# Transformer layer: layer norm, rotary attention and gated SiLU feed-forward

A Trainium2 kernel in raw Bass, and a series of changes to it. Each change is traced through the code, then its result is given.

The first phase walks the tokens in blocks of four 128-row tiles: it normalises them, forms rotated q and k split into a high and a low fp16 part, stores these in `qk_dram`, and runs the gated feed-forward into `y_dram`. The second phase walks `HEADS * TILES` tile steps and some more to drain. For each tile PE computes scores for a row maximum in banks 0 to 3 and DVE reduces them; once per head Pool splits the negated maxima into three fp16 parts; PE then repeats each tile's scores with that stabiliser, ACT takes the exponential, and PE weighs v in bank 7. The quotients are then projected and added to the stored rows. Each engine has its own instruction stream, and hand-counted semaphores order them; loop bodies add `SLOTS * i` or `UNROLL * i` terms to the counts.

## The inputs

The reference program's inputs, by name, type and shape:

~~~text
L0_attn_x: float32 [4, 2048, 256]
L0_attn_w_qkv: float32 [768, 256]
L0_attn_w_out: float32 [256, 256]
L0_ffn_w_gate: int32 [768, 256]
L0_ffn_w_up: int32 [768, 256]
L0_ffn_w_down: int32 [256, 768]
~~~

## The kernel

This version passes the check below. Parts that the changes do not touch are left out, as marked.

~~~python
from contextlib import ExitStack
import concourse.bass as bass
from concourse import mybir
F32 = mybir.dt.float32
BF16 = mybir.dt.bfloat16
F16 = mybir.dt.float16
I32 = mybir.dt.int32
ALU = mybir.AluOpType
ACT = mybir.ActivationFunctionType
AX = mybir.AxisListType
RMAX = bass.bass_isa.ReduceOp.max
P = 128
DH = 16
BANK = 512
TILES = 16
BLK = 4
PARTS = 2
Q_PART = [0, 1, 0]
K_PART = [0, 0, 1]
ROWS = len(Q_PART) * DH
HALF = 64
STAB_PARTS = 3
STAB_STEPS = 5
QK_LOADS = 2 * (2 + 2)
SLOTS = 4
LAG = 3
RING = 3
Y_BUFS = 8
UNROLL = SLOTS * TILES
PRODUCTS = [(0, 0), (0, 1), (1, 0)]
EXACT_PRODUCTS = [(0, 0), (1, 0)]
EPS = 1e-5
QUANT_SCALE = 1.0 / 127.0
X_SCALE = 2.0 ** 11
QK_SCALE = 2.0 ** 3
STAB_ONE = 2.0 ** 15
W_SCALE = 2.0 ** 13
H_SCALE = 2.0 ** 10
EXACT_INT = 2.0 ** 11
EXPONENT = 0x7F800000
TWO_EXPONENTS = float(254 << 23)
def layer_program(nc, x, w_qkv, w_out, w_gate, w_up, w_down, cos_tab, sin_tab, ident_in, out, y_dram, qk_dram, inv_dram):
    TOKENS, D = x.shape
    HID = w_gate.shape[0]
    H = D // DH
    KT = D // P
    HT = HID // P
    NT = TOKENS // P
    NBLK = NT // BLK
    HEADS = (TOKENS // (TILES * P)) * H
    SCALE = float(DH) ** -0.5
# ... lines 52 to 56 left out
    def sb(stack, name, shape, dt=F32):
        return stack.enter_context(nc.sbuf_tensor(name, shape, dt))
    def sem(name):
        return keep.enter_context(nc.semaphore(name))
    PAIRS = BLK + HT
    PAIR_BANK = [6, 4, 2, 6, 4, 2, 6, 4, 2, 4]
    DOWN_BANK = [6, 7, 2, 3]
    H_BUFS = 4
    PREFIX = 3
    LN_STEPS = 5 + 3 * 4
    N_STAGED = 2 * KT
# ... lines 68 to 74 left out
    WCOLS = 3 * KT * D + 2 * KT * HID
# ... lines 76 to 83 left out
    NROW = 3 * D // P + 2 * HT
# ... lines 85 to 132 left out
        n0 += n
    n16 = NROW * D // 2
    nat16 = v_space[:, n0:n0 + 2 * n16].bitcast(F16).rearrange("p (a t c) -> p a t c", a=2, c=D)
    n0 += 2 * n16
    wdT32 = nat["dT"]
    sa.close()
    sB = ExitStack()
    q_op = sb(sB, "q_op", [P, SLOTS, TILES * P], F16)
    k_op = sb(sB, "k_op", [P, SLOTS, TILES * P], F16)
    probs = sb(sB, "probs", [P, 2, TILES * P])
    v_op = sb(sB, "v_op", [P, 2, TILES, 32])
    row_max = sb(sB, "row_max", [P, 2, TILES, 2])
    neg_max = sb(sB, "neg_max", [P, TILES])
    neg_rem = sb(sB, "neg_rem", [P, TILES])
    neg_unit = sb(sB, "neg_unit", [P, TILES])
    zero = sb(sB, "zero", [P, TILES])
    unit = sb(sB, "unit", [P, TILES])
    stab = sb(sB, "stab", [P, P // TILES, TILES], F16)
    stabT = sb(sB, "stabT", [STAB_PARTS * TILES, P], F16)
    acc_sb = sb(sB, "acc_sb", [P, 2, BANK])
    sums = sb(sB, "sums", [P, TILES])
    inv_sum = sb(sB, "inv_sum", [P, TILES])
    inv_rows = sb(sB, "inv_rows", [P, BANK])
    oT_first = sb(sB, "oT_first", [P, KT, TILES * P])
    y_in = sb(sB, "y_in", [P, Y_BUFS, BLK, D])
    sB.close()
    def oT_of(n):
        if n == 0:
            return oT_first[:, :, :]
        return v_space[:, (n - 1) * TILES * D:n * TILES * D].rearrange("p (k n) -> p k n", k=KT)
    psum = keep.enter_context(nc.psum_tensor("psum", [P, 8 * BANK], F32))
    def bank(n, cols=BANK):
        return psum[:, n * BANK:n * BANK + cols]
    wqkv_loaded = sem("wqkv_loaded")
# ... lines 167 to 202 left out
    staged_out = sem("staged_out")
    down_full = sem("down_full")
    y_ready = sem("y_ready")
    y_out = sem("y_out")
    b_const = sem("b_const")
    qk_loaded = [sem(f"qk_loaded{s}") for s in range(SLOTS)]
    stab_loaded = sem("stab_loaded")
    s1_full = sem("s1_full")
    s1_used = sem("s1_used")
    s2_full = sem("s2_full")
    s2_used = sem("s2_used")
    pv_done = sem("pv_done")
    acc_saved = sem("acc_saved")
    v_ready = sem("v_ready")
    max_ready = sem("max_ready")
    stab_step = sem("stab_step")
    sums_moved = sem("sums_moved")
    sum_inv = sem("sum_inv")
    inv_stored = sem("inv_stored")
    inv_spread = sem("inv_spread")
    o_ready = sem("o_ready")
    o_placed = sem("o_placed")
    proj_full = sem("proj_full")
    yin_loaded = [sem(f"yin_loaded{b}") for b in range(Y_BUFS)]
    res_ready = sem("res_ready")
    res_out = [sem(f"res_out{b}") for b in range(Y_BUFS)]
    wt_blocks = [(a, r0 + j, k) for a in range(2) for r0, n in ((0, 3 * D // P), (3 * D // P, HT), (3 * D // P + HT, HT))
                 for k in range(KT) for j in range(n)]
    WG = len(wt_blocks) // 8
    N1 = HEADS * TILES
    FIRST2 = TILES + LAG
    STAB_AT = TILES + 1
    SAVE_AT = FIRST2 + TILES + 1
    INV_AT = SAVE_AT + 6
    STEPS_B = N1 + (INV_AT - TILES) + 1
    STAB_ITEMS = 2
    HEAD_ITEMS = 4 * TILES + STAB_ITEMS
    assert HEAD_ITEMS % RING == 0
    PRO = INV_AT
    BODIES = (N1 - PRO) // UNROLL
    def head_of(g, at):
        h, r = divmod(g - at, TILES)
        return h if r == 0 and 0 <= h < HEADS else None
    def sequence_of(h):
        n = h >> (H.bit_length() - 1)
        if not isinstance(h, int):
            n.max_val = HEADS // H - 1
        return n
    def before(g, at):
        return min(max((g - at + TILES - 1) // TILES, 0), HEADS)
    def items_before(g):
        return 4 * min(max(g - FIRST2, 0), N1) + STAB_ITEMS * before(g, STAB_AT)
    def extra_items(g):
        return STAB_ITEMS * (head_of(g, STAB_AT) is not None)
    def run_steps(eng, step):
        for c in range(PRO):
            step(c, 0)
        if BODIES:
            with eng.Fori(0, BODIES) as i:
                for c in range(PRO, PRO + UNROLL):
                    step(c, i)
        for c in range(PRO + UNROLL * BODIES, STEPS_B):
            step(c, 0)
    MAT_MAX_READY, SCALES_READY, DOWN_SPLIT, LO_MAX_READY = 5, 20, 29, 31
    NQ = 3 * D // P
    NSPLIT = 2 + 2 * HT
    def split_unit(n):
        if n < 2:
            r0, r1 = ((0, 2 * D // P), (2 * D // P, NQ))[n]
            return nat["qkv"][:, r0:r1, :], scale_m[:, n:n + 1], slice(r0, r1)
        n -= 2
        return (nat["gi" if n < HT else "ui"][:, n % HT:n % HT + 1, :], scale_gu[:, n:n + 1],
                slice(NQ + n, NQ + n + 1))
    block = keep.enter_context(nc.Block())
    @block.sync
    def _(sp):
        sp.dma_start(ident[:, :], ident_in).then_inc(ident_loaded, 16)
        sp.dma_start(x_ln[:, :, :], x_blocks[0]).then_inc(x_loaded, 16)
        sp.dma_start(nat["qkv"], w_qkv.rearrange("(t p) c -> p t c", p=P)).then_inc(wqkv_loaded, 16)
        sp.dma_start(nat["gi"], w_gate.rearrange("(t p) c -> p t c", p=P)).then_inc(wgate_loaded, 16)
# ... lines 283 to 286 left out
        sp.dma_start(sin_t[:, :, :], sin_tab).then_inc(tables_loaded, 16)
        def load_x(k):
            sp.wait_ge(xn_ready, k)
            sp.dma_start(x_ln[:, :, :], x_blocks[k]).then_inc(x_loaded, 16)
        def block_a(k, left):
            if left >= 2:
                load_x(k + 2)
            sp.wait_ge(partsT_saved, BLK * (k + 1))
            for qg in range(2 * KT):
                dst = qk_dram[qg // KT, :, (qg % KT) * P:(qg % KT + 1) * P, bass.ds(k * (BLK * P), BLK * P)]
                sp.dma_start(dst.rearrange("a r n -> r a n"), staged[:, :, qg, :]).then_inc(staged_out, 16)
            sp.wait_ge(y_ready, BLK * (k + 1))
            sp.dma_start(y_blocks[k], y_blk[:, :, :]).then_inc(y_out, 16)
            if left >= 1:
                sp.dma_start(x_res[:, :, :], x_blocks[k + 1]).then_inc(xres_loaded, 16)
        sp.dma_start(x_res[:, :, :], x_blocks[0]).then_inc(xres_loaded, 16)
        load_x(1)
        block_a(0, 2)
# ... lines 305 to 307 left out
        block_a(NBLK - 1, 0)
        sp.wait_ge(staged_out, 16 * N_STAGED * NBLK)
        sp.wait_ge(y_out, 16 * NBLK)
        sp.wait_ge(down_full, BLK * NBLK)
        def load_head(hl, i):
            h = hl + SLOTS * i
            s = hl % SLOTS
            head = (h & (H - 1)) * DH
            tok = sequence_of(h) * (TILES * P)
            src = qk_dram[:, :, bass.ds(head, DH), bass.ds(tok, TILES * P)]
            for r in (0, HALF):
                sp.dma_start(q_op[r:r + 2 * DH, s, :], src[0, 0:2]).then_inc(qk_loaded[s], 16)
                sp.dma_start(k_op[r:r + DH, s, :], src[1, 0]).then_inc(qk_loaded[s], 16)
                sp.dma_start(q_op[r + 2 * DH:r + 3 * DH, s, :], src[0, 0]).then_inc(qk_loaded[s], 16)
                sp.dma_start(k_op[r + DH:r + 3 * DH, s, :], src[1, 0:2]).then_inc(qk_loaded[s], 16)
        def load_stab(hl, i):
            h = hl + SLOTS * i
            g = TILES * hl + STAB_AT
            sp.wait_ge(s2_used, items_before(g) + STAB_ITEMS + HEAD_ITEMS * SLOTS * i)
            for r in (0, HALF):
                dst = q_op[r + ROWS:r + ROWS + STAB_PARTS, hl % SLOTS, :].rearrange("a (t n) -> a t n", t=TILES)
                sp.dma_start(dst, stabT[:, :]).then_inc(stab_loaded, 16)
        def place_output(h):
            n, m = divmod(h, H)
            u = h % 2
            sp.wait_ge(acc_saved, h + 1)
            for j in range(4):
                sp.dma_start(sums[32 * j:32 * j + 32, :], acc_sb[32 * j + DH:32 * j + DH + 1, u, :]).then_inc(sums_moved, 16)
# ... lines 336 to 338 left out
            for j in range(4):
                sp.dma_start(inv_rows[32 * j:32 * j + DH, :],
                             inv_dram[:, j * BANK:(j + 1) * BANK].to_broadcast([DH, BANK])).then_inc(inv_spread, 16)
            sp.wait_ge(o_ready, h + 1)
            row = m * DH % P
# ... lines 344 to 346 left out
        def load_y(k):
            b, r = k % Y_BUFS, k // Y_BUFS
            if r >= 1:
                sp.wait_ge(res_out[b], 16 * r)
            sp.dma_start(y_in[:, b], y_blocks[k]).then_inc(yin_loaded[b], 16)
        def store_out(k):
            sp.wait_ge(res_ready, 2 * (k + 1))
            sp.dma_start(out_blocks[k], y_in[:, k % Y_BUFS]).then_inc(res_out[k % Y_BUFS], 16)
        sp.wait_ge(b_const, 2)
        load_head(0, 0)
        load_head(1, 0)
        sp.wait_ge(b_const, 7)
        for h in range(HEADS):
            load_stab(h, 0)
# ... lines 361 to 367 left out
        STORED_EARLY = 4
# ... lines 369 to 377 left out
        for b in range(Y_BUFS):
            sp.wait_ge(res_out[b], 16 * (NBLK // Y_BUFS))
    @block.tensor
    def _(pe):
        def turn_x(k, first):
            pe.wait_ge(xn_ready, k + 1)
            if not first:
                pe.wait_ge(partsT_saved, BLK * k)
            for c in range(KT):
                for t in range(BLK):
                    mm = pe.transpose(bank(c)[:, t * P:(t + 1) * P], xn[:, t, c * P:(c + 1) * P], ident[:, :])
                mm.then_inc(xT_full, 1)
# ... lines 390 to 417 left out
        pe.wait_ge(wd_saved, 1 + HT)
        def block_a(k, last, ffn_products):
            def take_pair(u):
                if u < 3:
# ... lines 422 to 444 left out
            for j in range(HT):
# ... lines 446 to 452 left out
                if 1 <= j <= BLK:
                    t = j - 1
                    pe.wait_ge(parts_ready, BLK * k + t + 1)
                    if t == 0:
                        pe.wait_ge(xT_saved, KT * (k + 1))
# ... lines 458 to 467 left out
            def down(t, hidden):
                for j in hidden:
                    for n, (hp, wp) in enumerate(ffn_products):
                        mm = pe.matmul(bank(DOWN_BANK[t], D), hT[:, hp, j, t * P:(t + 1) * P], wdT[:, wp, j, :],
                                       start=(j == 0 and n == 0), stop=(j == HT - 1 and n == len(ffn_products) - 1))
                return mm
            for n in (HT - 2, HT - 1, HT):
# ... lines 475 to 478 left out
                for t in range(PREFIX):
                    mm = down(t, range(HT - 2) if n == HT - 2 else [n - 1])
                    if n == HT:
                        mm.then_inc(down_full, 1)
            for t in range(PREFIX, BLK):
                down(t, range(HT)).then_inc(down_full, 1)
        def blocks_a(ffn_products):
            block_a(0, False, ffn_products)
            with pe.Fori(1, NBLK - 1) as k:
                block_a(k, False, ffn_products)
            block_a(NBLK - 1, True, ffn_products)
# ... lines 490 to 493 left out
        with pe.Else():
            blocks_a(PRODUCTS)
        pe.wait_ge(b_const, 7)
        pe.wait_ge(y_ready, BLK * NBLK)
        pe.wait_ge(partsT_saved, BLK * NBLK)
        def project(q):
            k, t = divmod(q, BLK)
            if q == 0:
                pe.wait_ge(s1_used, 2 * N1)
            if t == 0:
                pe.wait_ge(o_placed, 64 * H * (k // BLK + 1))
# ... lines 505 to 507 left out
            for c in range(KT):
                mm = pe.matmul(psum[:, 2 * (k % 2) * BANK + t * D:2 * (k % 2) * BANK + (t + 1) * D],
                               oT_of(k // BLK)[:, c, tok * P:(tok + 1) * P], woT[:, c, :], start=(c == 0), stop=(c == KT - 1))
            if t % 2 == 1:
                mm.then_inc(proj_full, 1)
        def max_half(c, i, half):
            hl, t = divmod(c, TILES)
            if t == 0 and half == 0:
                pe.wait_ge(qk_loaded[hl % SLOTS], 16 * QK_LOADS * (hl // SLOTS + 1 + i))
            n = 2 * c + half
            if n >= 2:
                pe.wait_ge(s1_used, n - 1 + 2 * UNROLL * i)
            s = hl % SLOTS
            for j in range(2):
                cols = (2 * half + j) * BANK
                r = HALF * j
                mm = pe.matmul(bank(2 * half + j), q_op[r:r + ROWS, s, t * P:(t + 1) * P], k_op[r:r + ROWS, s, cols:cols + BANK],
                               start=True, stop=True)
            mm.then_inc(s1_full, 1)
        def step(c, i):
            item = items_before(c)
            def take_bank(item):
                if item >= RING:
                    pe.wait_ge(s2_used, item - RING + 1 + HEAD_ITEMS * SLOTS * i)
                return 4 + item % RING
            if c < N1:
                max_half(c, i, 0)
            h = head_of(c, STAB_AT)
            if h is not None:
                pe.wait_ge(stab_step, STAB_STEPS * (h + 1 + SLOTS * i))
                b = take_bank(item)
                pe.transpose(bank(b).bitcast(F16)[:, 0:P], stab[:, :, :].rearrange("p a t -> p (a t)"),
                             identh[:, :]).then_inc(s2_full, STAB_ITEMS)
                item += STAB_ITEMS
            g2 = c - FIRST2
            def weigh_v(g3):
                if 0 <= g3 < N1:
                    h, t = divmod(g3, TILES)
                    if t == 0:
                        pe.wait_ge(v_ready, h + 1 + SLOTS * i)
                        if h >= 1:
                            pe.wait_ge(acc_saved, h + SLOTS * i)
                    pe.wait_ge(s2_used, items_before(c - 1) + extra_items(c - 1) + 4 + HEAD_ITEMS * SLOTS * i)
                    for j in range(4):
                        mm = pe.matmul(bank(7)[32 * j:32 * j + 32, :], v_op[:, h % 2, t, :], probs[:, g3 % 2, j * BANK:(j + 1) * BANK],
                                       start=(t == 0), stop=(t == TILES - 1), tile_position=(0, 32 * j))
                    mm.then_inc(pv_done, 1)
            for j in range(4):
                if j == 2 and c < N1:
                    max_half(c, i, 1)
                if j == 3:
                    weigh_v(g2 - 1)
                if 0 <= g2 < N1:
                    h, t = divmod(g2, TILES)
                    if t == 0 and j == 0:
                        pe.wait_ge(stab_loaded, 32 * (h + 1 + SLOTS * i))
                    b = take_bank(item)
                    r = HALF * (j % 2)
                    e = r + ROWS + STAB_PARTS
                    pe.matmul(bank(b), k_op[r:e, h % SLOTS, t * P:(t + 1) * P], q_op[r:e, h % SLOTS, j * BANK:(j + 1) * BANK],
                              start=True, stop=True).then_inc(s2_full, 1)
                    item += 1
            if c > N1:
                project(c - N1 - 1)
# ... lines 572 to 575 left out
    def _(act):
        def x_hi(k):
            for c in range(KT):
                act.wait_ge(xT_full, KT * k + c + 1)
                nc.scalar.activation(xnT[:, 0, c, :], bank(c), ACT.Copy, scale=X_SCALE).then_inc(xT_saved, 1)
        x_hi(0)
        act.wait_ge(prep, SCALES_READY)
        for n in range(NSPLIT):
            src, sc, rows = split_unit(n)
            nc.scalar.activation(nat16[:, 0, rows, :], src, ACT.Copy, scale=sc).then_inc(hi_ready, 1)
        act.wait_ge(wd_full, 1)
        nc.scalar.activation(woT[:, :, :].rearrange("p k e -> p (k e)"), bank(0), ACT.Copy).then_inc(wd_saved, 1)
        act.wait_ge(wd_full, 2)
        for j in range(HT):
            nc.scalar.activation(wdT32[:, j, :], psum[:, BANK + j * D:BANK + (j + 1) * D], ACT.Copy,
                                 scale=h_inv[:, j:j + 1]).then_inc(wd_saved, 1)
        w_flat = w16[:, :, :].rearrange("p a n -> p (a n)")
        for grp in range(WG):
            act.wait_ge(wt_full, grp + 1)
            nc.scalar.activation(w_flat[:, grp * 8 * P:(grp + 1) * 8 * P], bank(4 + grp % 4).bitcast(F16),
                                 ACT.Copy).then_inc(wt_saved, 1)
        def h_hi(k, j):
            act.wait_ge(pair_used, PAIRS * k + BLK + j + 1)
            nc.scalar.activation(hT[:, 0, j, :], h32[:, j % H_BUFS, :], ACT.Copy).then_inc(hhi_ready, 1)
        def hi_part(k, t):
            act.wait_ge(qk_ready, BLK * k + t + 1)
            if not (isinstance(k, int) and k == 0):
                act.wait_ge(partsT_full, BLK * k)
            nc.scalar.activation(parts[:, t, 0, :], qk_rot[:, t, :], ACT.Copy).then_inc(part_hi, 1)
        def block_a(k, last):
            for t in range(BLK):
                hi_part(k, t)
            for j in range(HT):
                act.wait_ge(pair_full, PAIRS * k + BLK + j + 1)
                nc.scalar.activation(silu[:, j % 2, :], bank(PAIR_BANK[BLK + j]), ACT.Silu,
                                     scale=gate_fix[:, j:j + 1]).then_inc(silu_ready, 1)
                if 1 <= j <= BLK:
                    t = j - 1
                    if t == 0 and not (isinstance(k, int) and k == 0):
                        act.wait_ge(staged_out, 16 * N_STAGED * k)
                    act.wait_ge(partsT_full, BLK * k + t + 1)
                    nc.scalar.activation(staged[:, :, :, t * P:(t + 1) * P],
                                         bank(0).bitcast(F16).rearrange("p (a q n) -> p a q n", a=PARTS, q=2 * KT),
                                         ACT.Copy).then_inc(partsT_saved, 1)
                    h_hi(k, j - 1)
                if j >= BLK:
                    h_hi(k, j)
            if not last:
                x_hi(k + 1)
        block_a(0, False)
        with act.Fori(1, NBLK - 1) as k:
            block_a(k, False)
        block_a(NBLK - 1, True)
        act.wait_ge(down_full, BLK * NBLK)
        act.wait_ge(y_ready, BLK * NBLK)
        act.wait_ge(y_out, 16 * NBLK)
        act.wait_ge(staged_out, 16 * N_STAGED * NBLK)
        act.wait_ge(prep, SCALES_READY)
        to_score = act.alloc_register("to_score")
        act.reg_load(to_score, exp_scale[0:1, 1:2].bitcast(I32))
        def step(c, i):
            item = items_before(c)
            def arrived(item, n=1):
                act.wait_ge(s2_full, item + n + HEAD_ITEMS * SLOTS * i)
                return 4 + item % RING
            h = head_of(c, SAVE_AT)
            if h is not None:
                act.wait_ge(pv_done, TILES * (h + 1 + SLOTS * i))
                if h >= 2:
                    act.wait_ge(o_placed, 64 * (h - 1 + SLOTS * i))
                nc.scalar.activation(acc_sb[:, h % 2, :], bank(7), ACT.Copy).then_inc(acc_saved, 1)
            h = head_of(c, STAB_AT)
            if h is not None:
                if h >= 1:
                    act.wait_ge(stab_loaded, 32 * (h + SLOTS * i))
                b = arrived(item, STAB_ITEMS)
                nc.scalar.activation(stabT[:, :], bank(b).bitcast(F16)[0:STAB_PARTS * TILES, 0:P], ACT.Copy).then_inc(s2_used, STAB_ITEMS)
                item += STAB_ITEMS
            g2 = c - FIRST2
            if 0 <= g2 < N1:
                if g2 >= 2:
                    act.wait_ge(pv_done, g2 - 1 + UNROLL * i)
                for j in range(4):
                    b = arrived(item)
                    nc.scalar.activation(probs[:, g2 % 2, j * BANK:(j + 1) * BANK], bank(b), ACT.Exp,
                                         scale=to_score).then_inc(s2_used, 1)
                    item += 1
        run_steps(act, step)
    @block.gpsimd
    def _(pool):
        pool.wait_ge(ident_loaded, 16)
        nc.gpsimd.tensor_copy(identh[:, :], ident[:, :]).then_inc(identh_ready, 1)
        pool.wait_ge(wdown_loaded, 16)
        nc.gpsimd.tensor_copy(nat["d"], nat["di"]).then_inc(down_float, 1)
        pool.wait_ge(prep, MAT_MAX_READY)
        pool.wait_ge(identh_ready, 1)
        pool.wait_ge(down_float, 1)
        nc.gpsimd.partition_all_reduce(mat_max[:, 1, :], mat_max[:, 0, :], P, RMAX).then_inc(mat_reduced, 1)
        pool.wait_ge(down_ready, 1)
        pool.wait_ge(mat_reduced, 1)
        nc.gpsimd.partition_all_reduce(down_max[:, 1, :], down_max[:, 0, :], P, RMAX).then_inc(mat_reduced, 1)
        pool.wait_ge(prep, LO_MAX_READY)
        pool.wait_ge(mat_reduced, 2)
        nc.gpsimd.partition_all_reduce(lo_max[:, 2, 0:1], lo_max[:, 1, 0:1], P, RMAX).then_inc(lo_bits_ready, 1)
        def qk_sum(k, t):
            pool.wait_ge(rope_ready, BLK * k + t + 1)
            if not (isinstance(k, int) and k == 0):
                pool.wait_ge(parts_ready, BLK * (k - 1) + t + 1)
            nc.gpsimd.tensor_tensor(qk_rot[:, t, :], rot_c[:, t % 2, :], rot_s[:, t % 2, :],
                                    ALU.add).then_inc(qk_ready, 1)
        def lo_part(k, t):
            pool.wait_ge(part_hi, BLK * k + t + 1)
            nc.gpsimd.tensor_tensor(parts[:, t, 1, :], qk_rot[:, t, :], parts[:, t, 0, :],
                                    ALU.subtract).then_inc(parts_ready, 1)
        def h_lo(k, j):
            pool.wait_ge(hhi_ready, HT * k + j + 1)
            nc.gpsimd.tensor_tensor(hT[:, 1, j, :], h32[:, j % H_BUFS, :], hT[:, 0, j, :], ALU.subtract).then_inc(hlo_ready, 1)
        def block_a(k):
            qk_sum(k, 0)
            qk_sum(k, 1)
            lo_part(k, 0)
            qk_sum(k, 2)
            lo_part(k, 1)
            qk_sum(k, 3)
            lo_part(k, 2)
            h_lo(k, 0)
            lo_part(k, 3)
            h_lo(k, 1)
            for j in range(2, HT - 1):
                h_lo(k, j)
        block_a(0)
        with pool.Fori(1, NBLK) as k:
            block_a(k)
        pool.wait_ge(down_full, BLK * NBLK)
        pool.wait_ge(y_ready, BLK * NBLK)
        pool.wait_ge(y_out, 16 * NBLK)
        pool.wait_ge(staged_out, 16 * N_STAGED * NBLK)
        nc.gpsimd.memset(k_op[32:HALF, :, :], STAB_ONE).then_inc(b_const, 1)
        pool.wait_ge(b_const, 1)
        nc.gpsimd.memset(k_op[HALF + 32:P, :, :], STAB_ONE).then_inc(b_const, 1)
        pool.wait_ge(b_const, 2)
        nc.gpsimd.memset(v_op[:, :, :, DH:32], 1.0).then_inc(b_const, 1)
        pool.wait_ge(b_const, 3)
        nc.gpsimd.memset(inv_rows[:, :], 0.0).then_inc(b_const, 1)
        pool.wait_ge(b_const, 4)
        nc.gpsimd.memset(stab[:, :, :], 0.0).then_inc(b_const, 1)
        pool.wait_ge(b_const, 5)
        nc.gpsimd.memset(zero[:, :], 0.0).then_inc(b_const, 1)
        pool.wait_ge(b_const, 6)
        nc.gpsimd.memset(unit[:, :], 1.0 / STAB_ONE).then_inc(b_const, 1)
        pool.wait_ge(b_const, 7)
        def split_max(h, first):
            n = STAB_STEPS * h
            pool.wait_ge(max_ready, h + 1)
            nc.gpsimd.tensor_tensor(neg_unit[:, :], neg_max[:, :], unit[:, :], ALU.mult).then_inc(stab_step, 1)
            if not first:
                pool.wait_ge(stab_loaded, 32 * h)
            pool.wait_ge(stab_step, n + 1)
            nc.gpsimd.tensor_tensor(stab[:, 0, :], neg_unit[:, :], zero[:, :], ALU.add).then_inc(stab_step, 1)
            pool.wait_ge(stab_step, n + 2)
            nc.gpsimd.tensor_tensor(neg_rem[:, :], neg_unit[:, :], stab[:, 0, :], ALU.subtract).then_inc(stab_step, 1)
            pool.wait_ge(stab_step, n + 3)
            nc.gpsimd.tensor_tensor(stab[:, 1, :], neg_rem[:, :], zero[:, :], ALU.add).then_inc(stab_step, 1)
            pool.wait_ge(stab_step, n + 4)
            nc.gpsimd.tensor_tensor(stab[:, 2, :], neg_rem[:, :], stab[:, 1, :], ALU.subtract).then_inc(stab_step, 1)
        def copy_v(h):
            if h >= 2:
                pool.wait_ge(pv_done, TILES * (h - 1))
            n, m = divmod(h, H)
            src = v_all[:, n * TILES:(n + 1) * TILES, m:m + 1, :].rearrange("p t a d -> p t (a d)")
            nc.gpsimd.tensor_copy(v_op[:, h % 2, :, 0:DH], src).then_inc(v_ready, 1)
        def divide(h):
            u = h % 2
            pool.wait_ge(acc_saved, h + 1)
            pool.wait_ge(inv_spread, 64 * (h + 1))
            nc.gpsimd.tensor_tensor(acc_sb[:, u, :], acc_sb[:, u, :], inv_rows[:, :], ALU.mult).then_inc(o_ready, 1)
        for h in range(HEADS):
            copy_v(h)
            split_max(h, h == 0)
            if h >= 1:
                divide(h - 1)
        divide(HEADS - 1)
    @block.vector
    def _(dve):
        def row_stats(k):
            dve.wait_ge(x_loaded, 16 * (k + 1))
            for t in range(BLK):
                ins = nc.vector.bn_stats(stats[:, t, :], x_ln[:, t, :])
            ins.then_inc(ln_step, 1)
            dve.wait_ge(ln_step, LN_STEPS * k + 1)
        def ln_steps(k, n):
            count = [LN_STEPS * k + n]
            def done(ins):
                count[0] = count[0] + 1
                ins.then_inc(ln_step, 1)
            def wait():
                dve.wait_ge(ln_step, count[0])
            return done, wait
        def ln_seed(k):
            done, wait = ln_steps(k, 1)
            for t in range(BLK):
                ins = nc.vector.bn_aggr(mv[:, t, :], stats[:, t, :])
            done(ins)
            wait()
            done(nc.vector.tensor_scalar(ve[:, :], mv[:, :, 1], EPS, None, ALU.add))
            wait()
            done(nc.vector.tensor_scalar(seed[:, :], ve[:, :].bitcast(I32), 1, None, ALU.logical_shift_right))
            wait()
            done(nc.vector.tensor_scalar(rs[:, 0, :].bitcast(I32), seed[:, :], -1.0, float(0x5F3759DF), ALU.mult, ALU.add))
            wait()
        def ln_newton(k, r):
            done, wait = ln_steps(k, 5 + 4 * r)
            done(nc.vector.tensor_tensor(nt_a[:, r, :], rs[:, r, :], rs[:, r, :], ALU.mult))
            wait()
            done(nc.vector.tensor_tensor(nt_b[:, r, :], nt_a[:, r, :], ve[:, :], ALU.mult))
            wait()
            done(nc.vector.tensor_scalar(nt_a[:, r, :], nt_b[:, r, :], -0.5, 1.5, ALU.mult, ALU.add))
            wait()
            done(nc.vector.tensor_tensor(rs[:, r + 1, :], rs[:, r, :], nt_a[:, r, :], ALU.mult))
            wait()
        def normalise(k, first):
            if not first:
                dve.wait_ge(xT_full, KT * k)
            for t in range(BLK):
                ins = nc.vector.tensor_scalar(xn[:, t, :], x_ln[:, t, :], mv[:, t, 0:1], rs[:, 3, t:t + 1],
                                              ALU.subtract, ALU.mult)
            ins.then_inc(xn_ready, 1)
        def x_lo(k, c):
            dve.wait_ge(xT_saved, KT * k + c + 1)
            nc.vector.scalar_tensor_tensor(xnT[:, 1, c, :], bank(c), X_SCALE, xnT[:, 0, c, :], ALU.mult,
                                           ALU.subtract).then_inc(xlo_ready, 1)
# ... lines 807 to 812 left out
        def step_done(ins):
            count[0] += 1
            ins.then_inc(prep, 1)
        def wait_prep():
            dve.wait_ge(prep, count[0])
        def powers(dst_pow, dst_inv, src):
            step_done(nc.vector.tensor_scalar(dst_pow.bitcast(I32), src.bitcast(I32), EXPONENT, None, ALU.bitwise_and))
            wait_prep()
            step_done(nc.vector.tensor_scalar(dst_inv.bitcast(I32), dst_pow.bitcast(I32), -1.0, TWO_EXPONENTS, ALU.mult, ALU.add))
# ... lines 822 to 865 left out
        dve.wait_ge(wd_saved, 1 + HT)
        nc.vector.tensor_reduce(down_max[:, 0, :], wdT32, AX.XY, ALU.max, apply_absolute_value=True).then_inc(down_ready, 1)
        dve.wait_ge(mat_reduced, 2)
        step_done(nc.vector.tensor_scalar(down_max[:, 2, :], down_max[:, 1, :], 1e-30, None, ALU.max))
# ... lines 870 to 884 left out
        def rope(k, t):
# ... lines 886 to 888 left out
            G = 2 * H
# ... lines 890 to 894 left out
            HF = DH // 2
# ... lines 896 to 903 left out
            nc.vector.tensor_scalar(v_all[:, bass.ds(tile, 1), :, :].rearrange("p a h d -> p (a h d)"), bank(b, D), fix_m[:, 1:2],
                                    None, ALU.mult).then_inc(pair_used, 1)
        def gate_up(k, j):
            dve.wait_ge(silu_ready, HT * k + j + 1)
            dve.wait_ge(pair_full, PAIRS * k + BLK + j + 1)
            if j >= H_BUFS:
                dve.wait_ge(hlo_ready, HT * k + j - H_BUFS + 1)
            elif not (isinstance(k, int) and k == 0):
                dve.wait_ge(hlo_ready, HT * k)
            nc.vector.scalar_tensor_tensor(h32[:, j % H_BUFS, :], bank(PAIR_BANK[BLK + j] + 1), h_fix[:, j:j + 1], silu[:, j % 2, :],
                                           ALU.mult, ALU.mult).then_inc(pair_used, 1)
        def add_x(k, t):
            dve.wait_ge(down_full, BLK * k + t + 1)
            if t == 0:
                dve.wait_ge(xres_loaded, 16 * (k + 1))
                if not (isinstance(k, int) and k == 0):
                    dve.wait_ge(y_out, 16 * k)
            nc.vector.scalar_tensor_tensor(y_blk[:, t, :], bank(DOWN_BANK[t], D), fix_m[:, 2:3], x_res[:, t, :], ALU.mult,
                                           ALU.add).then_inc(y_ready, 1)
        def block_a(k, left):
            for t in range(BLK):
                rope(k, t)
            gate_up(k, 0)
            gate_up(k, 1)
            if isinstance(k, int) and k == 0:
                row_stats(1)
                ln_seed(1)
                for r in range(3):
                    ln_newton(1, r)
            gate_up(k, 2)
            if left >= 1:
                normalise(k + 1, False)
            gate_up(k, 3)
            gate_up(k, 4)
            gate_up(k, HT - 1)
            dve.wait_ge(hhi_ready, HT * (k + 1))
            dve.wait_ge(hlo_ready, HT * (k + 1) - 1)
            nc.vector.tensor_tensor(hT[:, 1, HT - 1, :], h32[:, (HT - 1) % H_BUFS, :], hT[:, 0, HT - 1, :],
                                    ALU.subtract).then_inc(hlo_ready, 1)
            if left >= 1:
                for c in range(KT):
                    x_lo(k + 1, c)
            if left >= 2:
                row_stats(k + 2)
            for t in range(PREFIX):
                add_x(k, t)
            if left >= 2:
                ln_seed(k + 2)
                ln_newton(k + 2, 0)
            for t in range(PREFIX, BLK):
                add_x(k, t)
            if left >= 2:
                ln_newton(k + 2, 1)
                ln_newton(k + 2, 2)
# ... lines 958 to 962 left out
        block_a(NBLK - 1, 0)
        dve.wait_ge(b_const, 7)
        def add_y(half):
            k, u = divmod(half, 2)
            b = k % Y_BUFS
            if u == 0:
                dve.wait_ge(yin_loaded[b], 16 * (k // Y_BUFS + 1))
            dve.wait_ge(proj_full, half + 1)
            nc.vector.tensor_tensor(y_in[:, b, 2 * u:2 * u + 2, :], bank(2 * (k % 2) + u).rearrange("p (t d) -> p t d", t=2),
                                    y_in[:, b, 2 * u:2 * u + 2, :], ALU.add).then_inc(res_ready, 1)
        def step(c, i):
            hl, t = divmod(c, TILES)
            h = head_of(c, TILES)
            if h is not None:
                dve.wait_ge(s1_used, 2 * TILES * (h + 1 + SLOTS * i))
                if h >= 1:
                    dve.wait_ge(stab_step, STAB_STEPS * (h + SLOTS * i))
                nc.vector.tensor_reduce(neg_max[:, :], row_max[:, h % 2, :, :], AX.X, ALU.max, negate=True).then_inc(max_ready, 1)
            h = head_of(c, INV_AT)
            if h is not None:
                dve.wait_ge(sums_moved, 64 * (h + 1 + SLOTS * i))
                if h >= 1:
                    dve.wait_ge(inv_stored, 16 * (h + SLOTS * i))
                nc.vector.reciprocal(inv_sum[:, :], sums[:, :]).then_inc(sum_inv, 1)
            if c < N1:
                for half in range(2):
                    dve.wait_ge(s1_full, 2 * c + half + 1 + 2 * UNROLL * i)
                    nc.vector.tensor_reduce(row_max[:, hl % 2, t, half:half + 1], psum[:, 2 * half * BANK:(2 * half + 2) * BANK],
                                            AX.X, ALU.max).then_inc(s1_used, 1)
            if c > N1 and (c - N1) % 2 == 0:
                add_y((c - N1) // 2 - 1)
        run_steps(dve, step)
        for half in range((STEPS_B - N1 - 1) // 2, 2 * NBLK):
            add_y(half)
    keep.close()
def kernel(**inputs):
    import numpy as np
    import concourse.bacc as bacc
    from concourse.bass_utils import run_bass_kernel_spmd
    xs = np.ascontiguousarray(inputs["L0_attn_x"])
    nb, L, D = xs.shape
    n_tok = nb * L
    half = DH // 2
    inv_freq = (np.float32(1.0) / np.power(np.float32(10000.0), np.arange(half, dtype=np.float32) / np.float32(half))).astype(np.float32)
    ang = np.arange(L, dtype=np.float32)[:, None] * inv_freq[None, :]
    cos, sin = np.cos(ang).astype(np.float32), np.sin(ang).astype(np.float32)
    unit = np.float32(QK_SCALE / (X_SCALE * W_SCALE))
    cos, sin = cos * unit, sin * unit
    cos = np.tile(cos, (nb, 1)).reshape(n_tok // P, P, half).transpose(1, 0, 2)
    sin = np.tile(np.concatenate([-sin, sin], axis=1), (nb, 1)).reshape(n_tok // P, P, DH).transpose(1, 0, 2)
# ... lines 1013 to 1024 left out
    ins = [nc.dram_tensor(n, a.shape, mybir.dt.from_np(a.dtype), kind="ExternalInput").ap() for n, a in arrays.items()]
    out = nc.dram_tensor("out_y", (n_tok, D), F32, kind="ExternalOutput").ap()
    y_dram = nc.dram_tensor("y_dram", (n_tok, D), F32, kind="Internal").ap()
    qk_dram = nc.dram_tensor("qk_dram", (2, PARTS, D, n_tok), F16, kind="Internal").ap()
    inv_dram = nc.dram_tensor("inv_dram", (1, L), F32, kind="Internal").ap()
# ... lines 1030 to 1033 left out
~~~

## The check

Each version is built for the chip and then run in the instruction-level simulator with its race detector on. The run must end, and the outputs must be finite and agree with the reference within bounds. A version can fail by a data race (a PSUM bank conflict among them), a semaphore race, a deadlock, NaN or inf, wrong values, a read of memory that it has not written, or a refusal by the build. The simulator fills memory that was never written with NaN and refuses most reads of bytes that still belong to an earlier tile.

## Change 1, to the kernel above

This one passes the check and is taken as given; later changes start from it.

~~~diff
--- before.py
+++ after.py
@@ -216,6 +216,9 @@
     v_ready = sem("v_ready")
     max_ready = sem("max_ready")
     stab_step = sem("stab_step")
+    neg_ready = sem("neg_ready")
+    diff_full = sem("diff_full")
+    over_ready = sem("over_ready")
     sums_moved = sem("sums_moved")
     sum_inv = sem("sum_inv")
     inv_stored = sem("inv_stored")
~~~

## Change 2, on top of change 1

~~~diff
--- before.py
+++ after.py
@@ -26,6 +26,9 @@
 LAG = 3
 RING = 3
 Y_BUFS = 8
+LOWEST = -3.0e38
+DIFF_EVERY = 4
+DIFF_AT = 3
 UNROLL = SLOTS * TILES
 PRODUCTS = [(0, 0), (0, 1), (1, 0)]
 EXACT_PRODUCTS = [(0, 0), (1, 0)]
@@ -142,6 +145,8 @@
     probs = sb(sB, "probs", [P, 2, TILES * P])
     v_op = sb(sB, "v_op", [P, 2, TILES, 32])
     row_max = sb(sB, "row_max", [P, 2, TILES, 2])
+    k_neg = sb(sB, "k_neg", [P, 2, 2, BANK], F16)
+    over = sb(sB, "over", [P, 2, BANK])
     neg_max = sb(sB, "neg_max", [P, TILES])
     neg_rem = sb(sB, "neg_rem", [P, TILES])
     neg_unit = sb(sB, "neg_unit", [P, TILES])
@@ -251,6 +256,19 @@
         if not isinstance(h, int):
             n.max_val = HEADS // H - 1
         return n
+    DIFFS = TILES // DIFF_EVERY
+    def diff_of(c, half):
+        h, t = divmod(c, TILES)
+        if h == 0:
+            return 2 * c + half
+        if half == 1 and t % DIFF_EVERY == DIFF_AT and c < N1:
+            return 2 * TILES + DIFFS * (h - 1) + t // DIFF_EVERY
+        return None
+    def half_of(d):
+        if d < 2 * TILES:
+            return d
+        h, n = divmod(d - 2 * TILES, DIFFS)
+        return 2 * (TILES * (h + 1) + DIFF_EVERY * n + DIFF_AT) + 1
     def before(g, at):
         return min(max((g - at + TILES - 1) // TILES, 0), HEADS)
     def items_before(g):
@@ -521,6 +539,16 @@
             if n >= 2:
                 pe.wait_ge(s1_used, n - 1 + 2 * UNROLL * i)
             s = hl % SLOTS
+            if diff_of(c, half) is not None:
+                pe.wait_ge(neg_ready, hl + 1 + SLOTS * i)
+                a = 2 * half * BANK
+                q_tile = q_op[HALF:HALF + ROWS, s, t * P:(t + 1) * P]
+                pe.matmul(bank(2 * half + 1), q_tile, k_op[HALF:HALF + ROWS, s, a + BANK:a + 2 * BANK], start=True, stop=False)
+                pe.matmul(bank(2 * half + 1), q_tile, k_neg[HALF:HALF + ROWS, hl % 2, half, :],
+                          start=False, stop=True).then_inc(diff_full, 1)
+                pe.matmul(bank(2 * half), q_op[0:ROWS, s, t * P:(t + 1) * P], k_op[0:ROWS, s, a:a + BANK],
+                          start=True, stop=True).then_inc(s1_full, 1)
+                return
             for j in range(2):
                 cols = (2 * half + j) * BANK
                 r = HALF * j
@@ -638,6 +666,14 @@
         act.reg_load(to_score, exp_scale[0:1, 1:2].bitcast(I32))
         def step(c, i):
             item = items_before(c)
+            def positive_part(half):
+                d = diff_of(c, half)
+                if d is None:
+                    return
+                if d >= 2:
+                    act.wait_ge(s1_used, half_of(d - 2) + 1 + 2 * UNROLL * i)
+                act.wait_ge(diff_full, d + 1 + DIFFS * SLOTS * i)
+                nc.scalar.activation(over[:, d % 2, :], bank(2 * half + 1), ACT.Relu).then_inc(over_ready, 1)
             def arrived(item, n=1):
                 act.wait_ge(s2_full, item + n + HEAD_ITEMS * SLOTS * i)
                 return 4 + item % RING
@@ -654,11 +690,14 @@
                 b = arrived(item, STAB_ITEMS)
                 nc.scalar.activation(stabT[:, :], bank(b).bitcast(F16)[0:STAB_PARTS * TILES, 0:P], ACT.Copy).then_inc(s2_used, STAB_ITEMS)
                 item += STAB_ITEMS
+            positive_part(0)
             g2 = c - FIRST2
-            if 0 <= g2 < N1:
-                if g2 >= 2:
-                    act.wait_ge(pv_done, g2 - 1 + UNROLL * i)
-                for j in range(4):
+            if 2 <= g2 < N1:
+                act.wait_ge(pv_done, g2 - 1 + UNROLL * i)
+            for j in range(4):
+                if j == 2:
+                    positive_part(1)
+                if 0 <= g2 < N1:
                     b = arrived(item)
                     nc.scalar.activation(probs[:, g2 % 2, j * BANK:(j + 1) * BANK], bank(b), ACT.Exp,
                                          scale=to_score).then_inc(s2_used, 1)
@@ -752,8 +791,19 @@
             pool.wait_ge(acc_saved, h + 1)
             pool.wait_ge(inv_spread, 64 * (h + 1))
             nc.gpsimd.tensor_tensor(acc_sb[:, u, :], acc_sb[:, u, :], inv_rows[:, :], ALU.mult).then_inc(o_ready, 1)
+        def negate(h):
+            pool.wait_ge(qk_loaded[h % SLOTS], 16 * QK_LOADS * (h // SLOTS + 1))
+            if h >= 2:
+                pool.wait_ge(s1_full, 2 * TILES * (h - 1))
+            halves = k_op[HALF:P, h % SLOTS, :].rearrange("p (a b n) -> p a b n", a=2, b=2)
+            first = 0 if h == 0 else 1
+            nc.gpsimd.tensor_scalar(k_neg[HALF:P, h % 2, first:2, :], halves[:, first:2, 0, :], -1.0, None,
+                                    ALU.mult).then_inc(neg_ready, 1)
+        negate(0)
         for h in range(HEADS):
             copy_v(h)
+            if h + 1 < HEADS:
+                negate(h + 1)
             split_max(h, h == 0)
             if h >= 1:
                 divide(h - 1)
@@ -989,12 +1039,19 @@
                 nc.vector.reciprocal(inv_sum[:, :], sums[:, :]).then_inc(sum_inv, 1)
             if c < N1:
                 for half in range(2):
+                    d = diff_of(c, half)
                     dve.wait_ge(s1_full, 2 * c + half + 1 + 2 * UNROLL * i)
+                    if d is not None:
+                        dve.wait_ge(over_ready, d + 1 + DIFFS * SLOTS * i)
+                        nc.vector.tensor_tensor_reduce(over[:, d % 2, :], bank(2 * half), over[:, d % 2, :], 1.0, LOWEST,
+                                                       ALU.add, ALU.max, row_max[:, hl % 2, t, half:half + 1]).then_inc(s1_used, 1)
+                        continue
                     nc.vector.tensor_reduce(row_max[:, hl % 2, t, half:half + 1], psum[:, 2 * half * BANK:(2 * half + 2) * BANK],
                                             AX.X, ALU.max).then_inc(s1_used, 1)
             if c > N1 and (c - N1) % 2 == 0:
                 add_y((c - N1) // 2 - 1)
-        run_steps(dve, step)
+        for c in range(STEPS_B):
+            step(c, 0)
         for half in range((STEPS_B - N1 - 1) // 2, 2 * NBLK):
             add_y(half)
     keep.close()
~~~

The change forms some row maxima as one score bank plus the Relu of a difference, using k_neg on partitions from HALF up, and unrolls the vector steps. Two things are to be checked: whether negate has filled each k_neg partition and half before max_half reads it, and whether over and bank(2 * half + 1) are rewritten only after their readers have finished.

`negate(h)` adds one to `neg_ready`, and `max_half` waits for `hl + 1 + SLOTS * i` before reading partitions 64 to 111 of `k_neg`. The write covers 64 to 127, with both halves for head 0 and half 1 later, as `diff_of` selects. The Relu for `d` waits until `s1_used` shows `d - 2` reduced, and that reduction waited for `over_ready`. Both places hold.

What decides is on Pool. `negate(0)` works on `k_op[HALF:P, ...]`, 64 partitions; `copy_v(0)` follows on all 128. The Trainium skill's GPSIMD page says that consecutive Pool instructions are no barrier between Q7 cores: each core moves on once its own 16-partition share is done. Shares count from the instruction's first partition, so core 0 reads partitions 64 to 79 in `negate(0)`. In `copy_v(0)` they are core 4's, and core 4 had no share in `negate(0)`.

`copy_v(0)` skips its `if h >= 2` wait, and only PE awaits `neg_ready`. Two cores read the same 16 partitions unordered: a data race, though the bytes differ.

Verdict: it fails with a data race.

Result: the version failed with a data race.

~~~text
RaceCondition: Serialization hazard (Pool instruction with Q7 core 0 reading SBUF partitions 64-79 then Pool instruction with Q7 core 4 reading SBUF partitions 64-79): the earlier instruction is Pool instruction #227 and engine Pool is only synchronized with Pool instructions through #226 when the current instruction issues; two Q7 cores both reading, or both writing, the same 16 SBUF partitions at the same time can corrupt data and hang the Pool engine (seen on trn2 hardware). Make the Pool engine wait for the earlier instruction's completion before it issues the current one.
Earlier instruction:
[cut]
~~~

## Change 3, on top of change 1

~~~diff
--- before.py
+++ after.py
@@ -26,6 +26,9 @@
 LAG = 3
 RING = 3
 Y_BUFS = 8
+LOWEST = -3.0e38
+DIFF_EVERY = 4
+DIFF_AT = 3
 UNROLL = SLOTS * TILES
 PRODUCTS = [(0, 0), (0, 1), (1, 0)]
 EXACT_PRODUCTS = [(0, 0), (1, 0)]
@@ -142,6 +145,8 @@
     probs = sb(sB, "probs", [P, 2, TILES * P])
     v_op = sb(sB, "v_op", [P, 2, TILES, 32])
     row_max = sb(sB, "row_max", [P, 2, TILES, 2])
+    k_neg = sb(sB, "k_neg", [P, 2, 2, BANK], F16)
+    over = sb(sB, "over", [P, 2, BANK])
     neg_max = sb(sB, "neg_max", [P, TILES])
     neg_rem = sb(sB, "neg_rem", [P, TILES])
     neg_unit = sb(sB, "neg_unit", [P, TILES])
@@ -251,6 +256,19 @@
         if not isinstance(h, int):
             n.max_val = HEADS // H - 1
         return n
+    DIFFS = TILES // DIFF_EVERY
+    def diff_of(c, half):
+        h, t = divmod(c, TILES)
+        if h == 0:
+            return 2 * c + half
+        if half == 1 and t % DIFF_EVERY == DIFF_AT and c < N1:
+            return 2 * TILES + DIFFS * (h - 1) + t // DIFF_EVERY
+        return None
+    def half_of(d):
+        if d < 2 * TILES:
+            return d
+        h, n = divmod(d - 2 * TILES, DIFFS)
+        return 2 * (TILES * (h + 1) + DIFF_EVERY * n + DIFF_AT) + 1
     def before(g, at):
         return min(max((g - at + TILES - 1) // TILES, 0), HEADS)
     def items_before(g):
@@ -521,6 +539,16 @@
             if n >= 2:
                 pe.wait_ge(s1_used, n - 1 + 2 * UNROLL * i)
             s = hl % SLOTS
+            if diff_of(c, half) is not None:
+                pe.wait_ge(neg_ready, hl + 1 + SLOTS * i)
+                a = 2 * half * BANK
+                q_tile = q_op[HALF:HALF + ROWS, s, t * P:(t + 1) * P]
+                pe.matmul(bank(2 * half + 1), q_tile, k_op[HALF:HALF + ROWS, s, a + BANK:a + 2 * BANK], start=True, stop=False)
+                pe.matmul(bank(2 * half + 1), q_tile, k_neg[HALF:HALF + ROWS, hl % 2, half, :],
+                          start=False, stop=True).then_inc(diff_full, 1)
+                pe.matmul(bank(2 * half), q_op[0:ROWS, s, t * P:(t + 1) * P], k_op[0:ROWS, s, a:a + BANK],
+                          start=True, stop=True).then_inc(s1_full, 1)
+                return
             for j in range(2):
                 cols = (2 * half + j) * BANK
                 r = HALF * j
@@ -638,6 +666,14 @@
         act.reg_load(to_score, exp_scale[0:1, 1:2].bitcast(I32))
         def step(c, i):
             item = items_before(c)
+            def positive_part(half):
+                d = diff_of(c, half)
+                if d is None:
+                    return
+                if d >= 2:
+                    act.wait_ge(s1_used, half_of(d - 2) + 1 + 2 * UNROLL * i)
+                act.wait_ge(diff_full, d + 1 + DIFFS * SLOTS * i)
+                nc.scalar.activation(over[:, d % 2, :], bank(2 * half + 1), ACT.Relu).then_inc(over_ready, 1)
             def arrived(item, n=1):
                 act.wait_ge(s2_full, item + n + HEAD_ITEMS * SLOTS * i)
                 return 4 + item % RING
@@ -654,11 +690,14 @@
                 b = arrived(item, STAB_ITEMS)
                 nc.scalar.activation(stabT[:, :], bank(b).bitcast(F16)[0:STAB_PARTS * TILES, 0:P], ACT.Copy).then_inc(s2_used, STAB_ITEMS)
                 item += STAB_ITEMS
+            positive_part(0)
             g2 = c - FIRST2
-            if 0 <= g2 < N1:
-                if g2 >= 2:
-                    act.wait_ge(pv_done, g2 - 1 + UNROLL * i)
-                for j in range(4):
+            if 2 <= g2 < N1:
+                act.wait_ge(pv_done, g2 - 1 + UNROLL * i)
+            for j in range(4):
+                if j == 2:
+                    positive_part(1)
+                if 0 <= g2 < N1:
                     b = arrived(item)
                     nc.scalar.activation(probs[:, g2 % 2, j * BANK:(j + 1) * BANK], bank(b), ACT.Exp,
                                          scale=to_score).then_inc(s2_used, 1)
@@ -752,8 +791,19 @@
             pool.wait_ge(acc_saved, h + 1)
             pool.wait_ge(inv_spread, 64 * (h + 1))
             nc.gpsimd.tensor_tensor(acc_sb[:, u, :], acc_sb[:, u, :], inv_rows[:, :], ALU.mult).then_inc(o_ready, 1)
+        def negate(h):
+            pool.wait_ge(qk_loaded[h % SLOTS], 16 * QK_LOADS * (h // SLOTS + 1))
+            if h >= 2:
+                pool.wait_ge(s1_full, 2 * TILES * (h - 1))
+            halves = k_op[:, h % SLOTS, :].rearrange("p (a b n) -> p a b n", a=2, b=2)
+            first = 0 if h == 0 else 1
+            nc.gpsimd.tensor_scalar(k_neg[:, h % 2, first:2, :], halves[:, first:2, 0, :], -1.0, None,
+                                    ALU.mult).then_inc(neg_ready, 1)
+        negate(0)
         for h in range(HEADS):
             copy_v(h)
+            if h + 1 < HEADS:
+                negate(h + 1)
             split_max(h, h == 0)
             if h >= 1:
                 divide(h - 1)
~~~

The change makes max_half write a score difference to bank(2 * half + 1) for some tiles, from k_neg filled by negate, and adds a Relu of it into over. Two things are to be checked: whether row_max receives the maximum of both halves' scores for those tiles, and whether max_half rewrites bank(2 * half + 1) only after positive_part has read it.

For a difference tile PE leaves first-bank scores in `bank(2 * half)` and second-minus-first in `bank(2 * half + 1)`. DVE still runs `nc.vector.tensor_reduce` over `psum[:, 2 * half * BANK:(2 * half + 2) * BANK]`. `row_max` therefore gets the larger of scores and bare differences, not the maximum of both banks' scores. That is a fault of values, which no instruction traps.

`max_half` rewrites the bank once `s1_used` reaches `n - 1`. DVE raises `s1_used` after waiting for `s1_full` alone; `over_ready` is incremented but never awaited, so the count says nothing about the Relu. The same gap bites sooner, at `c` = 0, `half` = 0, `d` = 0. ACT skips its `if d >= 2` wait, needs only `diff_full` at 1, and reads bank 1. DVE needs only `s1_full` at 1 and reads banks 0 and 1. Neither waits for the other. The Trainium skill's PSUM page says that two engines on one bank and quadrant collide, reads included. This race comes before any rewrite of bank 1 and before outputs are compared.

Verdict: it fails with a data race.

Result: the version failed with a data race.

~~~text
PsumBankConflict: PSUM bank conflict (core 0): Activation READ(psum) and the earlier DVE READ(psum) both use PSUM bank 1, partitions 0-31, and nothing orders them: the earlier instruction is DVE instruction #1007 and engine Activation is only synchronized with DVE instructions through #1006. Two engines may not access one 2048-byte PSUM bank within the same 32-partition quadrant at the same time, reads included and whether or not their bytes overlap (here partitions 0-127 on DVE and 0-127 on Activation): the bank is one single-ported RAM per partition and the hardware does not arbitrate. On trn2 the NEFF runs to completion and NRT reports TRAINIUM_NC_ERROR_TYPE_PSUM_COLLISION (NRT_EXEC_COMPLETED_WITH_ERR, code 1004), a colliding read can return corrupted data and a colliding Activation or DVE write is mostly dropped; measured for every pairing of a PE write, an Activation read or write and a DVE read or write in one block, clean across quadrants and across banks. Order the two with a semaphore wait, or put them on different banks. (neuron-cc's scheduler fences such pairs, in a pass concourse does not run; Tile serializes the accesses to each PSUM bank.)
[cut]
~~~

## Change 4, on top of change 1

~~~diff
--- before.py
+++ after.py
@@ -26,6 +26,9 @@
 LAG = 3
 RING = 3
 Y_BUFS = 8
+LOWEST = -3.0e38
+DIFF_EVERY = 4
+DIFF_AT = 3
 UNROLL = SLOTS * TILES
 PRODUCTS = [(0, 0), (0, 1), (1, 0)]
 EXACT_PRODUCTS = [(0, 0), (1, 0)]
@@ -142,6 +145,8 @@
     probs = sb(sB, "probs", [P, 2, TILES * P])
     v_op = sb(sB, "v_op", [P, 2, TILES, 32])
     row_max = sb(sB, "row_max", [P, 2, TILES, 2])
+    k_neg = sb(sB, "k_neg", [P, 2, 2, BANK], F16)
+    over = sb(sB, "over", [P, 2, BANK])
     neg_max = sb(sB, "neg_max", [P, TILES])
     neg_rem = sb(sB, "neg_rem", [P, TILES])
     neg_unit = sb(sB, "neg_unit", [P, TILES])
@@ -251,6 +256,19 @@
         if not isinstance(h, int):
             n.max_val = HEADS // H - 1
         return n
+    DIFFS = TILES // DIFF_EVERY
+    def diff_of(c, half):
+        h, t = divmod(c, TILES)
+        if h == 0:
+            return 2 * c + half
+        if half == 1 and t % DIFF_EVERY == DIFF_AT and c < N1:
+            return 2 * TILES + DIFFS * (h - 1) + t // DIFF_EVERY
+        return None
+    def half_of(d):
+        if d < 2 * TILES:
+            return d
+        h, n = divmod(d - 2 * TILES, DIFFS)
+        return 2 * (TILES * (h + 1) + DIFF_EVERY * n + DIFF_AT) + 1
     def before(g, at):
         return min(max((g - at + TILES - 1) // TILES, 0), HEADS)
     def items_before(g):
@@ -521,6 +539,16 @@
             if n >= 2:
                 pe.wait_ge(s1_used, n - 1 + 2 * UNROLL * i)
             s = hl % SLOTS
+            if diff_of(c, half) is not None:
+                pe.wait_ge(neg_ready, hl + 1 + SLOTS * i)
+                a = 2 * half * BANK
+                q_tile = q_op[HALF:HALF + ROWS, s, t * P:(t + 1) * P]
+                pe.matmul(bank(2 * half + 1), q_tile, k_op[HALF:HALF + ROWS, s, a + BANK:a + 2 * BANK], start=True, stop=False)
+                pe.matmul(bank(2 * half + 1), q_tile, k_neg[HALF:HALF + ROWS, hl % 2, half, :],
+                          start=False, stop=True).then_inc(diff_full, 1)
+                pe.matmul(bank(2 * half), q_op[0:ROWS, s, t * P:(t + 1) * P], k_op[0:ROWS, s, a:a + BANK],
+                          start=True, stop=True).then_inc(s1_full, 1)
+                return
             for j in range(2):
                 cols = (2 * half + j) * BANK
                 r = HALF * j
@@ -638,6 +666,14 @@
         act.reg_load(to_score, exp_scale[0:1, 1:2].bitcast(I32))
         def step(c, i):
             item = items_before(c)
+            def positive_part(half):
+                d = diff_of(c, half)
+                if d is None:
+                    return
+                if d >= 2:
+                    act.wait_ge(s1_used, half_of(d - 2) + 1 + 2 * UNROLL * i)
+                act.wait_ge(diff_full, d + 1 + DIFFS * SLOTS * i)
+                nc.scalar.activation(over[:, d % 2, :], bank(2 * half + 1), ACT.Relu).then_inc(over_ready, 1)
             def arrived(item, n=1):
                 act.wait_ge(s2_full, item + n + HEAD_ITEMS * SLOTS * i)
                 return 4 + item % RING
@@ -654,11 +690,14 @@
                 b = arrived(item, STAB_ITEMS)
                 nc.scalar.activation(stabT[:, :], bank(b).bitcast(F16)[0:STAB_PARTS * TILES, 0:P], ACT.Copy).then_inc(s2_used, STAB_ITEMS)
                 item += STAB_ITEMS
+            positive_part(0)
             g2 = c - FIRST2
-            if 0 <= g2 < N1:
-                if g2 >= 2:
-                    act.wait_ge(pv_done, g2 - 1 + UNROLL * i)
-                for j in range(4):
+            if 2 <= g2 < N1:
+                act.wait_ge(pv_done, g2 - 1 + UNROLL * i)
+            for j in range(4):
+                if j == 2:
+                    positive_part(1)
+                if 0 <= g2 < N1:
                     b = arrived(item)
                     nc.scalar.activation(probs[:, g2 % 2, j * BANK:(j + 1) * BANK], bank(b), ACT.Exp,
                                          scale=to_score).then_inc(s2_used, 1)
@@ -752,8 +791,19 @@
             pool.wait_ge(acc_saved, h + 1)
             pool.wait_ge(inv_spread, 64 * (h + 1))
             nc.gpsimd.tensor_tensor(acc_sb[:, u, :], acc_sb[:, u, :], inv_rows[:, :], ALU.mult).then_inc(o_ready, 1)
+        def negate(h):
+            pool.wait_ge(qk_loaded[h % SLOTS], 16 * QK_LOADS * (h // SLOTS + 1))
+            if h >= 2:
+                pool.wait_ge(s1_full, 2 * TILES * (h - 1))
+            halves = k_op[:, h % SLOTS, :].rearrange("p (a b n) -> p a b n", a=2, b=2)
+            first = 0 if h == 0 else 1
+            nc.gpsimd.tensor_scalar(k_neg[:, h % 2, first:2, :], halves[:, first:2, 0, :], -1.0, None,
+                                    ALU.mult).then_inc(neg_ready, 1)
+        negate(0)
         for h in range(HEADS):
             copy_v(h)
+            if h + 1 < HEADS:
+                negate(h + 1)
             split_max(h, h == 0)
             if h >= 1:
                 divide(h - 1)
@@ -989,12 +1039,19 @@
                 nc.vector.reciprocal(inv_sum[:, :], sums[:, :]).then_inc(sum_inv, 1)
             if c < N1:
                 for half in range(2):
+                    d = diff_of(c, half)
                     dve.wait_ge(s1_full, 2 * c + half + 1 + 2 * UNROLL * i)
+                    if d is not None:
+                        dve.wait_ge(over_ready, d + 1 + DIFFS * SLOTS * i)
+                        nc.vector.tensor_tensor_reduce(over[:, d % 2, :], bank(2 * half), over[:, d % 2, :], 1.0, LOWEST,
+                                                       ALU.add, ALU.max, row_max[:, hl % 2, t, half:half + 1]).then_inc(s1_used, 1)
+                        continue
                     nc.vector.tensor_reduce(row_max[:, hl % 2, t, half:half + 1], psum[:, 2 * half * BANK:(2 * half + 2) * BANK],
                                             AX.X, ALU.max).then_inc(s1_used, 1)
             if c > N1 and (c - N1) % 2 == 0:
                 add_y((c - N1) // 2 - 1)
-        run_steps(dve, step)
+        for c in range(STEPS_B):
+            step(c, 0)
         for half in range((STEPS_B - N1 - 1) // 2, 2 * NBLK):
             add_y(half)
     keep.close()
~~~

The change forms some row maxima from a score bank plus the Relu of a difference, negates k_op over all partitions into k_neg, and unrolls the vector steps. Two things are to be checked: whether every k_op partition negate reads is written and not yet reloaded, and whether the over_ready and s1_used counts keep each over buffer intact until its reduction is done.

`negate(h)` reads all 128 partitions of slot `h % SLOTS`, so each Pool core keeps the same 16 partitions as in `copy_v`. `load_head` writes 0 to 47 and 64 to 111; the memsets, finished at `pool.wait_ge(b_const, 7)`, fill 32 to 63 and 96 to 127. The `qk_loaded` wait of 128 per load covers its eight transfers of 16. So every partition is written. PE awaits `neg_ready` at a head's first difference tile and reads that head's `k_op` again afterwards. The kernel above passes the race detector, so a reload of the slot follows those PE reads, and hence follows `negate(h)`.

`over` has two buffers, chosen by `d % 2`. Difference 38 is head 2, tile 11; ACT waits for `half_of(36) + 1` = 72, the reduction of tile 3. That reduction waits for `over_ready` at 37, works in place on `over`, and only then raises `s1_used`. A loop trip adds `DIFFS * SLOTS` = 16 differences and `2 * UNROLL` = 128 halves, so parity and counts agree with the unrolled DVE steps. Each buffer stays intact until it is reduced.

Verdict: it passes the check.

Result: the version passed the check.
